# A change to a kernel

A Trainium2 kernel in Tile for eight cores. Each change is traced through the code before it is run; then its result is given, and at the end why.

## The inputs

From the reference program:

~~~python
kernel_name = 'mk_conv_seq_d1_conv_nchw16_fcec8b'
_drawn_inputs = setup_float32
def setup_float32(seed: int = 0):
    np.random.seed(seed)
    _w = jnp.asarray
    def _rec_inputs():
        import jax
        import jax.numpy as jnp
        _gk = jax.random.key(0)
        x = -0.003879 + 1.002 * jax.random.normal(jax.random.fold_in(_gk, 1), (1, 16, 88, 88), jnp.float32)
        return x
    x = _rec_inputs()
    def _L0_conv_setup():
        import jax, jax.numpy as jnp
        import numpy as np
        NMEM, NSEQ, C, WF, HF = (30, 16, 256, 22, 22)
        WL, HL = (88, 88)
        ALPHA = 20.0
        def _bilinear(x, size):
            return jax.image.resize(x, x.shape[:-2] + tuple(size), method='bilinear', antialias=False)
        key = jax.random.key(0)
        k1, k2, k3, k4 = jax.random.split(key, 4)
        return {'test_scores': jax.random.normal(k1, (1, NSEQ, WL, HL), jnp.float32), 'train_labels': jax.random.uniform(k2, (NMEM, NSEQ, WL, HL), jnp.float32), 'test_feat': jax.random.normal(k3, (1, NSEQ, C, WF, HF), jnp.float32), 'train_feats': jax.random.normal(k4, (NMEM, NSEQ, C, WF, HF), jnp.float32), 'softmax_temp': jnp.full((1,), 50.0, jnp.float32)}
    _L0_conv_all = _L0_conv_setup()
    _L0_conv_in = {k: v for k, v in _L0_conv_all.items() if k in ('train_labels', 'test_feat', 'train_feats', 'softmax_temp', )}
    del _L0_conv_all
    return {
        "x": x,
        "L0_conv_train_labels": _L0_conv_in["train_labels"],
        "L0_conv_test_feat": _L0_conv_in["test_feat"],
        "L0_conv_train_feats": _L0_conv_in["train_feats"],
        "L0_conv_softmax_temp": _L0_conv_in["softmax_temp"],
    }
def setup_float32(seed=0):
    import zlib
    import numpy as np
    out = dict(_drawn_inputs(seed))
    spreads = {}
    factors = {'L0_conv_train_labels': 6.938, 'L0_conv_test_feat': 6.713, 'L0_conv_train_feats': 6.945}
    for name, (base, spread) in spreads.items():
        noise = np.random.default_rng([zlib.crc32(name.encode()), seed]).standard_normal(out[name].shape)
        drawn = base * np.exp(spread * noise) if base else spread * noise
        out[name] = jnp.asarray(drawn.astype(out[name].dtype))
    for name, factor in factors.items():
        out[name] = (out[name] * factor).astype(out[name].dtype)
    return out
def setup_inputs():
    return {k: jnp.asarray(v).astype(jnp.bfloat16) for k, v in setup_float32(0).items()}
~~~

## The kernel

This version passes the check below.

~~~python
import ml_dtypes
import numpy as np
import concourse.tile as tile
from concourse import bass, mybir
BF = mybir.dt.bfloat16
F32 = mybir.dt.float32
ACT = mybir.ActivationFunctionType
ALU = mybir.AluOpType
AX = mybir.AxisListType
ET = mybir.EngineType
NM, NS, P2 = 30, 2, 484
NJ = NM * P2
NCH = 114
MA = 26
IB = (0, 110, 228, 356)
BATCHES = ((1, 1, 2, 2, 4, 4, 4, 4, 4, 4), (4, 4, 4, 4, 4, 4, 4, 2))
ALL = ("core_a", "core_b", "hbm")
def input_shard_spec():
    return {
        "x": (None, ALL, None, None),
        "L0_conv_train_labels": (None, ALL, None, None),
        "L0_conv_test_feat": (None, ALL, None, None, None),
        "L0_conv_train_feats": (None, ALL, None, None, None),
    }
def _up_weights():
    u = np.zeros((22, 88), np.float32)
    for Y in range(88):
        src = (Y + 0.5) / 4 - 0.5
        y0 = int(np.floor(src))
        f = src - y0
        u[min(max(y0, 0), 21), Y] += 1 - f
        u[min(max(y0 + 1, 0), 21), Y] += f
    return u
def _row_plan():
    u = _up_weights()
    pairs, mats = [], []
    for x in range(22):
        rows = {}
        for y in range(22):
            i = x * 22 + y
            b = next((b for b in range(4) if IB[b] <= x * 22 and x * 22 + 22 <= IB[b] + 128), None)
            if b is None:
                b = next(b for b in range(4) if IB[b] <= i < IB[b] + 128)
            rows.setdefault(b, []).append((i - IB[b], y))
        out = []
        for b, lst in rows.items():
            m = np.zeros((128, 128), np.float32)
            for r, y in lst:
                m[r, :88] = u[y]
            out.append((b, len(mats)))
            mats.append(m)
        pairs.append(out)
    return pairs, np.stack(mats, 1)
def kernel(tc: tile.TileContext, ins: dict, outs: list) -> None:
    nc = tc.nc
    x_in = ins["x"]
    lab_in = ins["L0_conv_train_labels"]
    te_in = ins["L0_conv_test_feat"]
    tr_in = ins["L0_conv_train_feats"]
    temp_in = ins["L0_conv_softmax_temp"]
    out = outs[0]
    pairs, mats = _row_plan()
    n_mat = mats.shape[1]
    mk = np.zeros((128, NCH, 4), np.float32)
    m_of, straddle = [], []
    for k in range(NCH):
        j = 128 * k + np.arange(128)
        m0 = (128 * k) // P2
        m_of.append(m0)
        last = min(128 * k + 127, NJ - 1)
        straddle.append(last // P2 != m0)
        a = (j < (m0 + 1) * P2).astype(np.float32)
        mk[:, k, 0] = 0.25 * a
        mk[:, k, 1] = a
        mk[:, k, 2] = 0.25 * (1 - a)
        mk[:, k, 3] = 1 - a
    w0 = np.array([0.875, 0.625, 0.375, 0.125], np.float32)
    wx = np.stack([w0 * w0 / 29, 2 * w0 * w0[::-1] / 29, w0[::-1] ** 2 / 29, w0, w0[::-1]])
    wx = np.broadcast_to(wx[None, :, None, :], (128, 5, 23, 4))
    def const(name, a, dt=ml_dtypes.bfloat16):
        return nc.inline_tensor(np.ascontiguousarray(a.astype(dt)), name=name)
    u_d = const("c_up", mats)
    mk_d = const("c_mask", mk)
    id_d = const("c_ident", np.eye(128, dtype=np.float32))
    wx_d = const("c_wx", wx, np.float32)
    with (
        tc.sbuf_pool(name="cst", bufs=1) as cst,
        tc.sbuf_pool(name="feat", bufs=1) as feat,
        tc.sbuf_pool(name="sqp", bufs=2) as sqp,
        tc.sbuf_pool(name="ep", bufs=16) as ep,
        tc.sbuf_pool(name="sm", bufs=1) as sm,
        tc.tile_pool(name="dr", bufs=1, space=bass.MemoryType.DRAM) as drp,
        tc.psum_pool(name="ps", bufs=5) as psp,
        tc.psum_pool(name="acc", bufs=2) as accp,
        tc.psum_pool(name="nrm", bufs=1) as nrmp,
    ):
        te = cst.tile([128, NS, 2, P2], BF, name="te")
        tr = [feat.tile([128, 2, NJ], BF, name=f"tr{s}") for s in range(NS)]
        tcol = cst.tile([128, 1], BF, name="tcol")
        ones = cst.tile([128, 512], BF, name="ones")
        lab = [cst.tile([60, 11, 2, 88], BF, name=f"lab{s}") for s in range(NS)]
        lt = [cst.tile([NCH, 128], BF, name=f"lt{s}") for s in range(NS)]
        lsc = drp.tile([NS, NCH * 128], BF, name="lsc")
        mkt = cst.tile([128, NCH, 4], BF, name="mkt")
        ident = cst.tile([128, 128], BF, name="ident")
        ut = cst.tile([128, n_mat, 128], BF, name="ut")
        wxt = cst.tile([128, 5, 23, 4], F32, name="wxt")
        xs = cst.tile([88, NS, 88], BF, name="xs")
        m20 = cst.tile([128, 1], F32, name="m20")
        rn = [cst.tile([128, NCH], F32, name=f"rn{s}") for s in range(NS)]
        te_src = te_in.rearrange("o s (h c) x y -> c (o s) h (x y)", h=2)
        starts = []
        for s in range(NS):
            m = 0
            starts.append([])
            for n in BATCHES[s]:
                starts[s].append((m, n))
                m += n
        def load(s, g, engs=None):
            m, n = starts[s][g]
            for h in range(2):
                (engs[h] if engs else nc.sync).dma_start(
                    out=tr[s][:, h, m * P2:(m + n) * P2].rearrange("c (m j) -> c m j", m=n),
                    in_=tr_in[m:m + n, s, h * 128:(h + 1) * 128].rearrange("m c x y -> c m (x y)"),
                )
        def load_lab(s, eng):
            for yh in range(2):
                eng.dma_start(
                    out=lab[s][30 * yh:30 * yh + 30],
                    in_=lab_in[:, s, 44 * yh:44 * yh + 44].rearrange("m (y q) x -> m y q x", q=4)[:, :, 1:3, :],
                )
        def lab_down(s):
            t1 = sm.tile([60, 22, 22], BF, name="t1")
            lv = lab[s].rearrange("p y r (x q) -> p (y r) x q", q=4)
            nc.gpsimd.tensor_tensor(out=t1[:], in0=lv[:, :, :, 1], in1=lv[:, :, :, 2], op=ALU.add)
            ld = sm.tile([60, 11, 22], BF, name="ld")
            tv = t1.rearrange("p (y r) x -> p y r x", r=2)
            nc.gpsimd.tensor_tensor(out=ld[:], in0=tv[:, :, 0], in1=tv[:, :, 1], op=ALU.add)
            lv2 = lsc[s, 0:NJ].rearrange("(m h j) -> h m j", m=NM, h=2)
            for yh in range(2):
                nc.sync.dma_start(
                    out=lv2[yh], in_=ld[30 * yh:30 * yh + 30].rearrange("p y x -> p (y x)")
                )
            nc.sync.dma_start(
                out=lt[s][0:113], in_=lsc[s, 0:113 * 128].rearrange("(k j) -> k j", j=128)
            )
            nc.sync.dma_start(out=lt[s][113:114, 0:56], in_=lsc[s:s + 1, 113 * 128:NJ])
        def te_norm(s):
            te2 = sqp.tile([128, 2, P2], BF, name="te2", bufs=1)
            tn = psp.tile([128, 512], F32, name="ps")
            for h in range(2):
                nc.vector.tensor_mul(te2[:, h], te[:, s, h], te[:, s, h])
                nc.tensor.matmul(tn[:, :P2], lhsT=ones[:, :128], rhs=te2[:, h], start=h == 0, stop=h == 1)
            tl = sqp.tile([128, P2], F32, name="tl", bufs=1)
            nc.scalar.activation(tl[:], tn[:, :P2], ACT.Ln)
            rt = sqp.tile([128, P2], F32, name="rt", bufs=1)
            nc.scalar.activation(rt[:], tl[:], ACT.Exp, scale=-0.5)
            ts = cst.tile([128, 2, P2], BF, name=f"ts{s}")
            for h in range(2):
                nc.vector.scalar_tensor_tensor(
                    out=ts[:, h].rearrange("p (x y) -> p x y", x=22),
                    in0=te[:, s, h].rearrange("p (y x) -> p x y", y=22),
                    scalar=tcol[:, 0:1],
                    in1=rt.rearrange("p (y x) -> p x y", y=22),
                    op0=ALU.mult,
                    op1=ALU.mult,
                )
            return ts
        def labels(s):
            lp = nrmp.tile([128, NCH], BF, name="lp", tag="nrm")
            nc.tensor.transpose(lp[:], lt[s][:], ident[:NCH, :NCH])
            lb = sm.tile([128, NCH], BF, name="lb")
            nc.vector.tensor_copy(lb[:], lp[:])
            w = cst.tile([128, NCH, 4], BF, name=f"w{s}")
            mv = mkt.rearrange("p k (a b) -> p k a b", b=2)
            wv = w.rearrange("p k (a b) -> p k a b", b=2)
            for a in range(2):
                nc.vector.tensor_mul(wv[:, :, a, 0], lb[:], mv[:, :, a, 0])
                nc.gpsimd.tensor_copy(wv[:, :, a, 1], mv[:, :, a, 1])
            return w
        def norms(s, c0, c1):
            n = c1 - c0
            a, b = c0 * 128, min(c1 * 128, NJ)
            w = b - a
            sq = sqp.tile([128, 2, 2048], BF, name="sq")
            nc.vector.tensor_mul(sq[:, :, :w], tr[s][:, :, a:b], tr[s][:, :, a:b])
            ss = sqp.tile([128, 2048], BF, name="ss")
            if w < n * 128:
                nc.vector.memset(ss[:, w:n * 128], 1.0)
            nc.vector.tensor_add(ss[:, :w], sq[:, 0, :w], sq[:, 1, :w])
            npt = nrmp.tile([128, 16], F32, name="np", tag="nrm")
            for i in range(n):
                nc.tensor.matmul(
                    npt[:, i:i + 1], lhsT=ss[:, i * 128:(i + 1) * 128], rhs=ones[:, 0:1],
                    start=True, stop=True,
                )
            ln = sm.tile([128, 16], F32, name="ln", bufs=2)
            nc.scalar.activation(ln[:, :n], npt[:, :n], ACT.Ln)
            nc.scalar.activation(rn[s][:, c0:c1], ln[:, :n], ACT.Exp, scale=-0.5)
        ts = [None, None]
        w = [None, None]
        accs = [[None, None], [None, None]]
        ets = {}
        def main_mm(s, k):
            kk = min(128, NJ - 128 * k)
            p = psp.tile([128, 512], F32, name="ps")
            for h in range(2):
                nc.tensor.matmul(
                    p[:kk, :P2], lhsT=tr[s][:, h, k * 128:k * 128 + kk], rhs=ts[s][:, h],
                    start=h == 0, stop=h == 1,
                )
            e = ep.tile([128, P2], BF, name="e")
            nc.scalar.activation(e[:kk], p[:kk, :P2], ACT.Exp, scale=rn[s][:kk, k:k + 1])
            ets[s, k] = e
        k_last = [max(k for k in range(NCH) if m_of[k] < MA), NCH - 1]
        k_first = [0, min(k for k in range(NCH) if (128 * k + 127) // P2 >= MA)]
        def red(s, k):
            kk = min(128, NJ - 128 * k)
            e = ets.pop((s, k))
            segs = [(m_of[k], 0, 2 if straddle[k] else 1)]
            if straddle[k] and m_of[k] + 1 == MA:
                segs = [(MA - 1, 0, 1), (MA, 1, 1)]
            for m0, c0, nmm in segs:
                part = 0 if m0 < MA else 1
                base = m0 - (MA if part else 0)
                if accs[s][part] is None:
                    accs[s][part] = accp.tile([128, 4, 2 * MA], F32, name="acc")
                for b in range(4):
                    nc.tensor.matmul(
                        accs[s][part][:, b, 2 * base:2 * (base + nmm)],
                        lhsT=e[:kk, IB[b]:IB[b] + 128], rhs=w[s][:kk, k, 2 * c0:2 * (c0 + nmm)],
                        start=k == k_first[part] and b == 0, stop=k == k_last[part] and b == 3,
                        skip_group_check=True,
                    )
        snd = [cst.tile([128, 88], BF, name=f"snd{s}") for s in range(NS)]
        st = [{}, {}]
        MB = NM - MA
        def bc(t, a):
            return t[:, a:a + 23].unsqueeze(2).to_broadcast([128, 23, 4])
        def probs(s, part, n):
            av = accs[s][part][:, :, 0:2 * n].rearrange("p b (m t) -> p b m t", t=2)
            rec = sm.tile([128, 4, n], F32, name=f"rec{part}")
            nc.vector.reciprocal(rec[:], av[:, :, :, 1])
            pm = sm.tile([128, 4, n], F32, name=f"pm{part}")
            nc.vector.tensor_mul(pm[:], av[:, :, :, 0], rec[:])
            return pm
        def upsample(v, x0, x1, d, n):
            for x in range(x0, x1):
                pr = pairs[min(max(x - 1, 0), 21)]
                for i, (b, idx) in enumerate(pr):
                    nc.tensor.matmul(
                        v[:, x - x0, :n], lhsT=ut[:, idx], rhs=d[:, b, :n],
                        start=i == 0, stop=i == len(pr) - 1,
                    )
        def tail_a1(s):
            t = st[s]
            pm = probs(s, 0, MA)
            mu = sm.tile([128, 4], F32, name="mu")
            nc.vector.reduce_sum(mu[:], pm[:], axis=AX.X)
            nc.vector.tensor_scalar_mul(mu[:], mu[:], 1.0 / MA)
            mub = sm.tile([128, 4, MB], F32, name="mub")
            nc.vector.tensor_copy(mub[:], mu[:].unsqueeze(2).to_broadcast([128, 4, MB]))
            d = sm.tile([128, 4, MA + 2], BF, name="d")
            nc.vector.tensor_tensor(
                out=d[:, :, :MA], in0=pm[:], in1=mu[:].unsqueeze(2).to_broadcast([128, 4, MA]), op=ALU.subtract
            )
            nc.vector.tensor_copy(d[:, :, MA], mu[:])
            nc.vector.tensor_tensor(out=d[:, :, MA + 1], in0=mu[:], in1=d[:, :, MA], op=ALU.subtract)
            t["mub"], t["d"] = mub, d
        def tail_a2(s):
            t = st[s]
            vs = sm.tile([128, 24, MA + 2], F32, name="vs")
            for half in range(2):
                v = psp.tile([128, 12, MA + 2], F32, name="v", tag="ps")
                upsample(v, 12 * half, 12 * half + 12, t["d"], MA + 2)
                nc.vector.tensor_copy(vs[:, 12 * half:12 * half + 12], v[:])
            va = sm.tile([128, 24, MB + 1], F32, name="va")
            sa = sm.tile([128, 24, MB + 1], F32, name="sa")
            sb = sm.tile([128, 23, MB + 1], F32, name="sb")
            pa = sm.tile([128, 24, MA], F32, name="pa")
            nc.vector.tensor_mul(pa[:], vs[:, :, :MA], vs[:, :, :MA])
            nc.vector.reduce_sum(sa[:, :, MB], pa[:], axis=AX.X)
            pb = sm.tile([128, 23, MA], F32, name="pb")
            nc.vector.tensor_mul(pb[:], vs[:, 0:23, :MA], vs[:, 1:24, :MA])
            nc.vector.reduce_sum(sb[:, :, MB], pb[:], axis=AX.X)
            nc.vector.reduce_sum(va[:, :, MB], vs[:, :, :MA], axis=AX.X)
            M = sm.tile([128, 24], F32, name="M")
            nc.gpsimd.tensor_tensor(out=M[:], in0=vs[:, :, MA], in1=vs[:, :, MA + 1], op=ALU.add)
            q1 = sm.tile([128, 23, 4], F32, name="q1")
            q2 = sm.tile([128, 23, 4], F32, name="q2")
            nc.gpsimd.tensor_tensor(out=q1[:], in0=bc(M, 0), in1=wxt[:, 3], op=ALU.mult)
            nc.gpsimd.tensor_tensor(out=q2[:], in0=bc(M, 1), in1=wxt[:, 4], op=ALU.mult)
            um = sm.tile([128, 23, 4], F32, name="um")
            nc.gpsimd.tensor_tensor(out=um[:], in0=q1[:], in1=q2[:], op=ALU.add)
            t.update(va=va, sa=sa, sb=sb, um=um)
        def tail_b1(s):
            t = st[s]
            pm = probs(s, 1, MB)
            d4 = sm.tile([128, 4, MB], BF, name="d4")
            nc.vector.tensor_sub(d4[:], pm[:], t["mub"][:])
            t["d4"] = d4
        def tail_b2(s):
            t = st[s]
            va, sa, sb = t["va"], t["sa"], t["sb"]
            v = psp.tile([128, 24, MB], F32, name="v4", tag="ps")
            upsample(v, 0, 24, t["d4"], MB)
            nc.vector.tensor_copy(va[:, :, :MB], v[:])
            nc.vector.tensor_mul(sb[:, :, :MB], va[:, 0:23, :MB], va[:, 1:24, :MB])
            nc.gpsimd.tensor_tensor(out=sa[:, :, :MB], in0=va[:, :, :MB], in1=va[:, :, :MB], op=ALU.mult)
            S = sm.tile([128, 24], F32, name="S")
            A = sm.tile([128, 24], F32, name="A")
            B = sm.tile([128, 23], F32, name="B")
            nc.vector.reduce_sum(S[:], va[:], axis=AX.X)
            nc.vector.reduce_sum(B[:], sb[:], axis=AX.X)
            nc.vector.reduce_sum(A[:], sa[:], axis=AX.X)
            def tmp(name):
                return sm.tile([128, 23, 4], F32, name=name)
            u1, u2, us, uq, mean = tmp("u1"), tmp("u2"), tmp("us"), tmp("uq"), tmp("mean")
            nc.gpsimd.tensor_tensor(out=u1[:], in0=bc(S, 0), in1=wxt[:, 3], op=ALU.mult)
            nc.gpsimd.tensor_tensor(out=u2[:], in0=bc(S, 1), in1=wxt[:, 4], op=ALU.mult)
            nc.gpsimd.tensor_tensor(out=us[:], in0=u1[:], in1=u2[:], op=ALU.add)
            o1, o2, o3 = tmp("o1"), tmp("o2"), tmp("o3")
            nc.vector.tensor_mul(o2[:], bc(B, 0), wxt[:, 1])
            nc.vector.tensor_mul(o1[:], bc(A, 0), wxt[:, 0])
            nc.vector.tensor_mul(o3[:], bc(A, 1), wxt[:, 2])
            nc.vector.scalar_tensor_tensor(out=o1[:], in0=o1[:], scalar=1.0, in1=o2[:], op0=ALU.add, op1=ALU.add)
            nc.vector.scalar_tensor_tensor(
                out=uq[:], in0=us[:], scalar=-1.0 / (NM * (NM - 1)), in1=us[:], op0=ALU.mult, op1=ALU.mult
            )
            nc.vector.tensor_add(o1[:], o1[:], o3[:])
            nc.vector.tensor_add(o1[:], o1[:], uq[:])
            r = tmp("r")
            nc.vector.reciprocal(r[:], o1[:])
            nc.vector.scalar_tensor_tensor(
                out=mean[:], in0=us[:], scalar=1.0 / NM, in1=t["um"][:], op0=ALU.mult, op1=ALU.add
            )
            t.update(r=r, mean=mean)
        def tail_b3(s):
            t = st[s]
            c = sm.tile([128, 23, 4], F32, name="c")
            nc.scalar.activation(c[:], t["r"][:], ACT.Exp, scale=20.0, bias=m20[:])
            nc.vector.tensor_mul(c[:], c[:], t["mean"][:])
            nc.vector.tensor_add(
                snd[s][:88], c.rearrange("p k t -> p (k t)")[:88, 2:90], xs[:, s]
            )
        outv = out.rearrange("o (r s) y x -> s y (o r) x", r=8)
        def exchange(s):
            every = cst.tile([128, 8, 88], BF, name=f"every{s}")
            with tc.collective(replica_groups=[list(range(8))], shared_outs=[every[:88]], sems=1) as cc:
                (recv,) = cc.sems
                cc.remote_dma_broadcast_einops(every[:88], snd[s][:88], remote_sem=recv, repeat="R p f -> S p R f")
                cc.wait_inc(recv, 16, acquire=[every[:88]])
            nc.sync.dma_start(out=outv[s], in_=every[:88])
        todo = []
        for s in range(NS):
            prev = 0
            for m, n in starts[s]:
                c1 = NCH if m + n == NM else (m + n) * P2 // 128
                todo.append((s, prev, c1))
                prev = c1
        with tc.manual_schedule(engines={ET.PE, ET.Activation, ET.SP}):
            nc.sync.dma_start(out=te[:, 0, 0], in_=te_src[:, 0, 0])
            nc.scalar.dma_start(out=te[:, 0, 1], in_=te_src[:, 0, 1])
            load(0, 0, (nc.sync, nc.scalar))
            nc.scalar.preload_act_table_set("natural_log_exp_and_others")
            nc.vector.memset(ones[:], 1.0)
            nc.gpsimd.memset(m20[:], -20.0)
            load_lab(0, nc.gpsimd)
            nc.gpsimd.memset(lt[0][96:NCH], 0.0)
            nc.gpsimd.memset(lt[1][96:NCH], 0.0)
            nc.sync.dma_start(out=tcol[:], in_=temp_in[:].unsqueeze(0).to_broadcast([128, 1]))
            load(0, 1)
            load(0, 2)
            nc.sync.dma_start(out=ident[:], in_=id_d[:])
            nc.sync.dma_start(out=mkt[:], in_=mk_d[:])
            load(0, 3)
            lab_down(0)
            nc.sync.dma_start(out=te[:, 1], in_=te_src[:, 1])
            for g in range(4, len(starts[0])):
                load(0, g)
            load_lab(1, nc.sync)
            nc.sync.dma_start(out=ut[:], in_=u_d[:])
            nc.sync.dma_start(out=wxt[:], in_=wx_d[:])
            nc.sync.dma_start(out=xs[:], in_=x_in.rearrange("o s y x -> y (o s) x"))
            for g in range(len(starts[1])):
                load(1, g)
                if g == 0:
                    lab_down(1)
            warm = nrmp.tile([128, 512], F32, name="warm", tag="nrm")
            for i in range(6):
                nc.tensor.matmul(warm[:], lhsT=ones[:, :128], rhs=ones[:], start=True, stop=True)
            ts[0] = te_norm(0)
            norms(*todo[0])
            LAG = 3
            order = [(s, k) for s in range(NS) for k in range(NCH)]
            pend = []
            nxt = 1
            events = {}
            def at(n, f, *a):
                events.setdefault(n, []).append((f, a))
            def set_w(s):
                w[s] = labels(s)
            def set_ts(s):
                ts[s] = te_norm(s)
            at(9, set_w, 0)
            at(60, set_ts, 1)
            at(70, set_w, 1)
            for n, (s, k) in enumerate(order):
                main_mm(s, k)
                pend.append((s, k))
                if nxt < len(todo):
                    s2, a2, b2 = todo[nxt]
                    if n + 1 >= s2 * NCH + a2 - (2 if nxt < 4 else 6):
                        norms(s2, a2, b2)
                        nxt += 1
                for f, a in events.get(n, ()):
                    f(*a)
                reds = 0
                while n >= 11 and len(pend) > LAG and reds < 2:
                    q = pend.pop(0)
                    red(*q)
                    reds += 1
                    if q == (0, k_last[0]):
                        tail_a1(0)
                        at(n + 6, tail_a2, 0)
                    if q == (0, k_last[1]):
                        tail_b1(0)
                        at(n + 5, tail_b2, 0)
                        at(n + 18, tail_b3, 0)
                        at(n + 22, exchange, 0)
                    if q == (1, k_last[0]):
                        tail_a1(1)
                        at(n + 6, tail_a2, 1)
            for q in pend:
                red(*q)
            tail_b1(1)
            tail_b2(1)
            tail_b3(1)
            exchange(1)
~~~

## The check

Each version is built for the chip and then run in the instruction-level simulator with its race detector on. The run must end, and the outputs must be finite and agree with the reference within bounds. A version can fail by a data race, a semaphore race, a deadlock, NaN or inf, wrong values, a read of memory that it has not written, or a refusal by the build. The simulator fills memory that was never written with NaN and refuses most reads of bytes that still belong to an earlier tile. Tile gives a tile its slot at its first write; tiles of one tag take their slots in the order in which the code first writes them, while other ready work may be reordered; a deadlock over slots is found when the kernel is built.

## Change 1, to the kernel above

~~~diff
--- before.py
+++ after.py
@@ -13,7 +13,9 @@
 NCH = 114
 MA = 26
 IB = (0, 110, 228, 356)
-BATCHES = ((1, 1, 2, 2, 4, 4, 4, 4, 4, 4), (4, 4, 4, 4, 4, 4, 4, 2))
+BATCHES = ((1, 1, 1, 1, 1, 1, 1, 1, 2, 4, 4, 4, 4, 4), (4, 4, 4, 4, 4, 4, 4, 2))
+GROUPS = (0, 3, 7, 11, 15, 22, 30, 38, 46, 54, 62, 70, 78, 86, 94, 102, 110, 114)
+T_SAFE_BITS = 0x4270
 ALL = ("core_a", "core_b", "hbm")
 def input_shard_spec():
     return {
@@ -97,16 +99,19 @@
         te = cst.tile([128, NS, 2, P2], BF, name="te")
         tr = [feat.tile([128, 2, NJ], BF, name=f"tr{s}") for s in range(NS)]
         tcol = cst.tile([128, 1], BF, name="tcol")
-        ones = cst.tile([128, 512], BF, name="ones")
+        ones = cst.tile([128, 128], BF, name="ones")
         lab = [cst.tile([60, 11, 2, 88], BF, name=f"lab{s}") for s in range(NS)]
         lt = [cst.tile([NCH, 128], BF, name=f"lt{s}") for s in range(NS)]
         lsc = drp.tile([NS, NCH * 128], BF, name="lsc")
-        mkt = cst.tile([128, NCH, 4], BF, name="mkt")
+        w = [cst.tile([128, NCH, 4], BF, name=f"w{s}") for s in range(NS)]
+        pfb = [cst.tile([128, 4, NM], F32, name=f"pfb{s}") for s in range(NS)]
+        safe = cst.tile([128, 1], F32, name="safe")
         ident = cst.tile([128, 128], BF, name="ident")
         ut = cst.tile([128, n_mat, 128], BF, name="ut")
         wxt = cst.tile([128, 5, 23, 4], F32, name="wxt")
         xs = cst.tile([88, NS, 88], BF, name="xs")
         m20 = cst.tile([128, 1], F32, name="m20")
+        one = cst.tile([128, 1], F32, name="one")
         rn = [cst.tile([128, NCH], F32, name=f"rn{s}") for s in range(NS)]
         te_src = te_in.rearrange("o s (h c) x y -> c (o s) h (x y)", h=2)
         starts = []
@@ -138,67 +143,174 @@
             nc.gpsimd.tensor_tensor(out=ld[:], in0=tv[:, :, 0], in1=tv[:, :, 1], op=ALU.add)
             lv2 = lsc[s, 0:NJ].rearrange("(m h j) -> h m j", m=NM, h=2)
             for yh in range(2):
-                nc.sync.dma_start(
+                nc.gpsimd.dma_start(
                     out=lv2[yh], in_=ld[30 * yh:30 * yh + 30].rearrange("p y x -> p (y x)")
                 )
-            nc.sync.dma_start(
+            nc.gpsimd.dma_start(
                 out=lt[s][0:113], in_=lsc[s, 0:113 * 128].rearrange("(k j) -> k j", j=128)
             )
-            nc.sync.dma_start(out=lt[s][113:114, 0:56], in_=lsc[s:s + 1, 113 * 128:NJ])
-        def te_norm(s):
+            nc.gpsimd.dma_start(out=lt[s][113:114, 0:56], in_=lsc[s:s + 1, 113 * 128:NJ])
+        H = P2 // 2
+        ts = [cst.tile([128, 2, P2], BF, name=f"ts{s}") for s in range(NS)]
+        tn_st = [None, None]
+        def te_squares(s):
             te2 = sqp.tile([128, 2, P2], BF, name="te2", bufs=1)
-            tn = psp.tile([128, 512], F32, name="ps")
             for h in range(2):
                 nc.vector.tensor_mul(te2[:, h], te[:, s, h], te[:, s, h])
-                nc.tensor.matmul(tn[:, :P2], lhsT=ones[:, :128], rhs=te2[:, h], start=h == 0, stop=h == 1)
+            tn_st[s] = te2
+        def te_norm(s):
+            te2 = tn_st[s]
+            rt = sqp.tile([128, P2], F32, name="rt", bufs=1)
             tl = sqp.tile([128, P2], F32, name="tl", bufs=1)
-            nc.scalar.activation(tl[:], tn[:, :P2], ACT.Ln)
-            rt = sqp.tile([128, P2], F32, name="rt", bufs=1)
-            nc.scalar.activation(rt[:], tl[:], ACT.Exp, scale=-0.5)
-            ts = cst.tile([128, 2, P2], BF, name=f"ts{s}")
-            for h in range(2):
-                nc.vector.scalar_tensor_tensor(
-                    out=ts[:, h].rearrange("p (x y) -> p x y", x=22),
-                    in0=te[:, s, h].rearrange("p (y x) -> p x y", y=22),
-                    scalar=tcol[:, 0:1],
-                    in1=rt.rearrange("p (y x) -> p x y", y=22),
-                    op0=ALU.mult,
-                    op1=ALU.mult,
-                )
-            return ts
+            tn = psp.tile([128, 512], F32, name="ps")
+            for a in range(2):
+                c = slice(a * H, a * H + H)
+                for h in range(2):
+                    nc.tensor.matmul(tn[:, c], lhsT=ones[:], rhs=te2[:, h, c], start=h == 0, stop=h == 1)
+            for a in range(2):
+                c = slice(a * H, a * H + H)
+                nc.scalar.activation(tl[:, c], tn[:, c], ACT.Ln)
+                nc.scalar.activation(rt[:, c], tl[:, c], ACT.Exp, scale=-0.5)
+            tn_st[s] = rt
+        def te_scale(s):
+            rt = tn_st[s]
+            for a in range(2):
+                y = slice(11 * a, 11 * a + 11)
+                for h in range(2):
+                    nc.vector.scalar_tensor_tensor(
+                        out=ts[s][:, h].rearrange("p (x y) -> p x y", x=22)[:, :, y],
+                        in0=te[:, s, h].rearrange("p (y x) -> p x y", y=22)[:, :, y],
+                        scalar=tcol[:, 0:1],
+                        in1=rt.rearrange("p (y x) -> p x y", y=22)[:, :, y],
+                        op0=ALU.mult,
+                        op1=ALU.mult,
+                    )
         def labels(s):
             lp = nrmp.tile([128, NCH], BF, name="lp", tag="nrm")
             nc.tensor.transpose(lp[:], lt[s][:], ident[:NCH, :NCH])
             lb = sm.tile([128, NCH], BF, name="lb")
-            nc.vector.tensor_copy(lb[:], lp[:])
-            w = cst.tile([128, NCH, 4], BF, name=f"w{s}")
-            mv = mkt.rearrange("p k (a b) -> p k a b", b=2)
-            wv = w.rearrange("p k (a b) -> p k a b", b=2)
-            for a in range(2):
-                nc.vector.tensor_mul(wv[:, :, a, 0], lb[:], mv[:, :, a, 0])
-                nc.gpsimd.tensor_copy(wv[:, :, a, 1], mv[:, :, a, 1])
-            return w
-        def norms(s, c0, c1):
+            nc.vector.tensor_scalar_mul(lb[:], lp[:], safe[:, 0:1])
+            wn = w[s].rearrange("p k (a b) -> p k a b", b=2)[:, :, :, 0]
+            nc.vector.tensor_mul(wn, wn, lb[:].unsqueeze(2).to_broadcast([128, NCH, 2]))
+        nss = {}
+        def norm_squares(s, g):
+            c0, c1 = GROUPS[g], GROUPS[g + 1]
+            a, b = c0 * 128, min(c1 * 128, NJ)
+            wd = b - a
+            sq = sqp.tile([128, 2, 1024], BF, name="sq")
+            ss = sqp.tile([128, 1024], BF, name="ss", bufs=5)
+            if wd > 512:
+                for h in range(2):
+                    nc.vector.tensor_mul(sq[:, h, :wd], tr[s][:, h, a:b], tr[s][:, h, a:b])
+            else:
+                nc.vector.tensor_mul(sq[:, :, :wd], tr[s][:, :, a:b], tr[s][:, :, a:b])
+            if wd < (c1 - c0) * 128:
+                nc.vector.memset(ss[:, wd:(c1 - c0) * 128], 1.0)
+            nc.vector.tensor_add(ss[:, :wd], sq[:, 0, :wd], sq[:, 1, :wd])
+            nss[s, g] = ss
+        def norm_sums(s, g):
+            ss = nss.pop((s, g))
+            c0, c1 = GROUPS[g], GROUPS[g + 1]
             n = c1 - c0
-            a, b = c0 * 128, min(c1 * 128, NJ)
-            w = b - a
-            sq = sqp.tile([128, 2, 2048], BF, name="sq")
-            nc.vector.tensor_mul(sq[:, :, :w], tr[s][:, :, a:b], tr[s][:, :, a:b])
-            ss = sqp.tile([128, 2048], BF, name="ss")
-            if w < n * 128:
-                nc.vector.memset(ss[:, w:n * 128], 1.0)
-            nc.vector.tensor_add(ss[:, :w], sq[:, 0, :w], sq[:, 1, :w])
-            npt = nrmp.tile([128, 16], F32, name="np", tag="nrm")
+            npt = nrmp.tile([128, 8], F32, name="np", tag="nrm")
             for i in range(n):
                 nc.tensor.matmul(
                     npt[:, i:i + 1], lhsT=ss[:, i * 128:(i + 1) * 128], rhs=ones[:, 0:1],
                     start=True, stop=True,
                 )
-            ln = sm.tile([128, 16], F32, name="ln", bufs=2)
+            ln = sm.tile([128, 8], F32, name="ln", bufs=2)
             nc.scalar.activation(ln[:, :n], npt[:, :n], ACT.Ln)
             nc.scalar.activation(rn[s][:, c0:c1], ln[:, :n], ACT.Exp, scale=-0.5)
-        ts = [None, None]
-        w = [None, None]
+        def true_max_softmax():
+            f = tr[1].rearrange("p h j -> p (h j)")
+            pos = 0
+            def take(n, dt):
+                nonlocal pos
+                size = n * (2 if dt is F32 else 1)
+                v = f[:, pos:pos + size]
+                pos += size + size % 2
+                return v.bitcast(F32) if dt is F32 else v
+            onesf = take(128, F32)
+            ten = take(2 * P2, BF).rearrange("p (h i) -> p h i", h=2)
+            tex = take(2 * P2, BF).rearrange("p (h i) -> p h i", h=2)
+            trm = take(2 * P2, BF).rearrange("p (h i) -> p h i", h=2)
+            sqf = take(2 * P2, F32).rearrange("p (h i) -> p h i", h=2)
+            rrep = take(P2, F32)
+            lrow = take(22 * 2 * 88, BF).rearrange("p (y r x q) -> p (y r) x q", r=2, x=22, q=4)
+            lcol = take(44 * 22, F32).rearrange("p (y r x) -> p y r x", r=2, x=22)
+            lrep = take(P2, F32)
+            lg = take(P2, F32)
+            el = take(P2, F32)
+            rtp = take(4, F32)
+            small = take(4, F32)
+            nc.vector.memset(onesf, 1.0)
+            tf = take(2, F32)
+            nc.vector.tensor_copy(tf[:, 0:1], tcol[:])
+            for s in range(NS):
+                nc.gpsimd.dma_start(out=ten, in_=te_src[:, s])
+                for h in range(2):
+                    nc.vector.tensor_copy(
+                        tex[:, h].rearrange("p (x y) -> p x y", x=22),
+                        ten[:, h].rearrange("p (y x) -> p x y", y=22),
+                    )
+                nc.vector.tensor_mul(sqf, tex, tex)
+                rp = psp.tile([128, 512], F32, name="ps")
+                for b in range(4):
+                    for h in range(2):
+                        nc.tensor.matmul(
+                            rp[:, b:b + 1], lhsT=sqf[:, h, IB[b]:IB[b] + 128], rhs=onesf[:, 0:1],
+                            start=h == 0, stop=h == 1,
+                        )
+                nc.scalar.activation(rtp, rp[:, 0:4], ACT.Ln)
+                nc.scalar.activation(rtp, rtp, ACT.Exp, scale=-0.5)
+                nc.vector.tensor_scalar_mul(rtp, rtp, tf[:, 0:1])
+                for m in range(NM):
+                    nc.gpsimd.dma_start(
+                        out=trm, in_=tr_in[m, s].rearrange("(h c) x y -> c h (x y)", h=2)
+                    )
+                    for r in range(2):
+                        nc.gpsimd.dma_start(
+                            out=lrow.rearrange("p (y r) x q -> p y r (x q)", r=2)[:, :, r],
+                            in_=lab_in[m, s].rearrange("(y q) x -> y q x", q=4)[:, 1 + r]
+                            .unsqueeze(0).to_broadcast([128, 22, 88]),
+                        )
+                    nc.vector.tensor_mul(sqf, trm, trm)
+                    pn = psp.tile([128, 512], F32, name="ps")
+                    for h in range(2):
+                        nc.tensor.matmul(pn[:, :P2], lhsT=onesf, rhs=sqf[:, h], start=h == 0, stop=h == 1)
+                    nc.scalar.activation(rrep, pn[:, :P2], ACT.Ln)
+                    nc.scalar.activation(rrep, rrep, ACT.Exp, scale=-0.5)
+                    nc.vector.tensor_add(
+                        lcol.rearrange("p y r x -> p (y r) x"), lrow[:, :, :, 1], lrow[:, :, :, 2]
+                    )
+                    nc.vector.tensor_add(
+                        lrep.rearrange("p (y x) -> p y x", x=22), lcol[:, :, 0], lcol[:, :, 1]
+                    )
+                    for b in range(4):
+                        dp = psp.tile([128, 512], F32, name="ps")
+                        for h in range(2):
+                            nc.tensor.matmul(
+                                dp[:, :P2], lhsT=tex[:, h, IB[b]:IB[b] + 128], rhs=trm[:, h],
+                                start=h == 0, stop=h == 1,
+                            )
+                        nc.vector.scalar_tensor_tensor(
+                            out=lg, in0=dp[:, :P2], scalar=rtp[:, b:b + 1], in1=rrep,
+                            op0=ALU.mult, op1=ALU.mult,
+                        )
+                        nc.vector.reduce_max(small[:, 0:1], lg, axis=AX.X)
+                        nc.vector.tensor_scalar_mul(small[:, 0:1], small[:, 0:1], -1.0)
+                        nc.scalar.activation(
+                            el, lg, ACT.Exp, bias=small[:, 0:1], accum_out=small[:, 1:2]
+                        )
+                        nc.vector.tensor_mul(lg, el, lrep)
+                        nc.vector.reduce_sum(small[:, 2:3], lg, axis=AX.X)
+                        nc.vector.reciprocal(small[:, 3:4], small[:, 1:2])
+                        nc.vector.scalar_tensor_tensor(
+                            out=pfb[s][:, b, m:m + 1], in0=small[:, 2:3], scalar=0.25, in1=small[:, 3:4],
+                            op0=ALU.mult, op1=ALU.mult,
+                        )
+            nc.vector.memset(tcol[:], 0.0)
+            nc.vector.memset(safe[:], 0.0)
         accs = [[None, None], [None, None]]
         ets = {}
         def main_mm(s, k):
@@ -255,11 +367,15 @@
         def tail_a1(s):
             t = st[s]
             pm = probs(s, 0, MA)
+            nc.vector.tensor_add(pm[:], pm[:], pfb[s][:, :, :MA])
             mu = sm.tile([128, 4], F32, name="mu")
             nc.vector.reduce_sum(mu[:], pm[:], axis=AX.X)
             nc.vector.tensor_scalar_mul(mu[:], mu[:], 1.0 / MA)
             mub = sm.tile([128, 4, MB], F32, name="mub")
-            nc.vector.tensor_copy(mub[:], mu[:].unsqueeze(2).to_broadcast([128, 4, MB]))
+            nc.vector.tensor_tensor(
+                out=mub[:], in0=mu[:].unsqueeze(2).to_broadcast([128, 4, MB]), in1=pfb[s][:, :, MA:],
+                op=ALU.subtract,
+            )
             d = sm.tile([128, 4, MA + 2], BF, name="d")
             nc.vector.tensor_tensor(
                 out=d[:, :, :MA], in0=pm[:], in1=mu[:].unsqueeze(2).to_broadcast([128, 4, MA]), op=ALU.subtract
@@ -304,15 +420,15 @@
             va, sa, sb = t["va"], t["sa"], t["sb"]
             v = psp.tile([128, 24, MB], F32, name="v4", tag="ps")
             upsample(v, 0, 24, t["d4"], MB)
+            nc.scalar.activation(sa[:, :, :MB], v[:], ACT.Square)
             nc.vector.tensor_copy(va[:, :, :MB], v[:])
-            nc.vector.tensor_mul(sb[:, :, :MB], va[:, 0:23, :MB], va[:, 1:24, :MB])
-            nc.gpsimd.tensor_tensor(out=sa[:, :, :MB], in0=va[:, :, :MB], in1=va[:, :, :MB], op=ALU.mult)
             S = sm.tile([128, 24], F32, name="S")
             A = sm.tile([128, 24], F32, name="A")
             B = sm.tile([128, 23], F32, name="B")
+            nc.vector.tensor_mul(sb[:, :, :MB], va[:, 0:23, :MB], va[:, 1:24, :MB])
             nc.vector.reduce_sum(S[:], va[:], axis=AX.X)
+            nc.vector.reduce_sum(A[:], sa[:], axis=AX.X)
             nc.vector.reduce_sum(B[:], sb[:], axis=AX.X)
-            nc.vector.reduce_sum(A[:], sa[:], axis=AX.X)
             def tmp(name):
                 return sm.tile([128, 23, 4], F32, name=name)
             u1, u2, us, uq, mean = tmp("u1"), tmp("u2"), tmp("us"), tmp("uq"), tmp("mean")
@@ -320,25 +436,25 @@
             nc.gpsimd.tensor_tensor(out=u2[:], in0=bc(S, 1), in1=wxt[:, 4], op=ALU.mult)
             nc.gpsimd.tensor_tensor(out=us[:], in0=u1[:], in1=u2[:], op=ALU.add)
             o1, o2, o3 = tmp("o1"), tmp("o2"), tmp("o3")
-            nc.vector.tensor_mul(o2[:], bc(B, 0), wxt[:, 1])
             nc.vector.tensor_mul(o1[:], bc(A, 0), wxt[:, 0])
             nc.vector.tensor_mul(o3[:], bc(A, 1), wxt[:, 2])
-            nc.vector.scalar_tensor_tensor(out=o1[:], in0=o1[:], scalar=1.0, in1=o2[:], op0=ALU.add, op1=ALU.add)
+            nc.vector.tensor_mul(o2[:], bc(B, 0), wxt[:, 1])
+            nc.vector.tensor_add(o1[:], o1[:], o3[:])
             nc.vector.scalar_tensor_tensor(
                 out=uq[:], in0=us[:], scalar=-1.0 / (NM * (NM - 1)), in1=us[:], op0=ALU.mult, op1=ALU.mult
             )
-            nc.vector.tensor_add(o1[:], o1[:], o3[:])
+            nc.vector.tensor_add(o1[:], o1[:], o2[:])
             nc.vector.tensor_add(o1[:], o1[:], uq[:])
-            r = tmp("r")
-            nc.vector.reciprocal(r[:], o1[:])
             nc.vector.scalar_tensor_tensor(
                 out=mean[:], in0=us[:], scalar=1.0 / NM, in1=t["um"][:], op0=ALU.mult, op1=ALU.add
             )
-            t.update(r=r, mean=mean)
+            t.update(var=o1, mean=mean)
         def tail_b3(s):
             t = st[s]
             c = sm.tile([128, 23, 4], F32, name="c")
-            nc.scalar.activation(c[:], t["r"][:], ACT.Exp, scale=20.0, bias=m20[:])
+            nc.scalar.activation(c[:], t["var"][:], ACT.Ln, bias=one[:])
+            nc.scalar.activation(c[:], c[:], ACT.Exp, scale=-1.0)
+            nc.scalar.activation(c[:], c[:], ACT.Exp, scale=20.0, bias=m20[:])
             nc.vector.tensor_mul(c[:], c[:], t["mean"][:])
             nc.vector.tensor_add(
                 snd[s][:88], c.rearrange("p k t -> p (k t)")[:88, 2:90], xs[:, s]
@@ -351,72 +467,83 @@
                 cc.remote_dma_broadcast_einops(every[:88], snd[s][:88], remote_sem=recv, repeat="R p f -> S p R f")
                 cc.wait_inc(recv, 16, acquire=[every[:88]])
             nc.sync.dma_start(out=outv[s], in_=every[:88])
-        todo = []
-        for s in range(NS):
-            prev = 0
-            for m, n in starts[s]:
-                c1 = NCH if m + n == NM else (m + n) * P2 // 128
-                todo.append((s, prev, c1))
-                prev = c1
-        with tc.manual_schedule(engines={ET.PE, ET.Activation, ET.SP}):
-            nc.sync.dma_start(out=te[:, 0, 0], in_=te_src[:, 0, 0])
-            nc.scalar.dma_start(out=te[:, 0, 1], in_=te_src[:, 0, 1])
-            load(0, 0, (nc.sync, nc.scalar))
+        with tc.manual_schedule(engines={ET.PE, ET.Activation, ET.SP, ET.DVE, ET.Pool}):
+            nc.vector.memset(ones[:], 1.0)
+            for h in range(2):
+                nc.sync.dma_start(out=te[:, 0, h], in_=te_src[:, 0, h])
+            load(0, 0)
             nc.scalar.preload_act_table_set("natural_log_exp_and_others")
-            nc.vector.memset(ones[:], 1.0)
+            load_lab(0, nc.gpsimd)
+            nc.sync.dma_start(out=tcol[:], in_=temp_in[:].unsqueeze(0).to_broadcast([128, 1]))
+            nc.vector.memset(safe[:], 1.0)
             nc.gpsimd.memset(m20[:], -20.0)
-            load_lab(0, nc.gpsimd)
-            nc.gpsimd.memset(lt[0][96:NCH], 0.0)
-            nc.gpsimd.memset(lt[1][96:NCH], 0.0)
-            nc.sync.dma_start(out=tcol[:], in_=temp_in[:].unsqueeze(0).to_broadcast([128, 1]))
-            load(0, 1)
-            load(0, 2)
+            nc.gpsimd.memset(one[:], 1.0)
+            for s in range(NS):
+                nc.gpsimd.memset(pfb[s][:], 0.0)
+                nc.gpsimd.memset(lt[s][96:NCH], 0.0)
+            engs = [ET.PE, ET.Activation, ET.DVE, ET.Pool]
+            bits = nc.values_load(
+                temp_in[:].unsqueeze(0).bitcast(mybir.dt.uint16), engines=engs, min_val=0, max_val=65535
+            )
+            unsafe = (bits & 0x7FFF) > T_SAFE_BITS
+            for arm in tc.Switch({e: unsafe for e in engs}, 2):
+                if arm == 1:
+                    true_max_softmax()
+            def keep_warm(n):
+                warm = psp.tile([128, 512], F32, name="warm", tag="ps")
+                for i in range(n):
+                    nc.tensor.matmul(warm[:, :128], lhsT=ones[:], rhs=ones[:], start=True, stop=True)
+            for g in range(1, 3):
+                load(0, g)
             nc.sync.dma_start(out=ident[:], in_=id_d[:])
-            nc.sync.dma_start(out=mkt[:], in_=mk_d[:])
-            load(0, 3)
-            lab_down(0)
+            nc.sync.dma_start(out=w[0][:], in_=mk_d[:])
+            for g in range(3, len(starts[0])):
+                load(0, g)
             nc.sync.dma_start(out=te[:, 1], in_=te_src[:, 1])
-            for g in range(4, len(starts[0])):
-                load(0, g)
             load_lab(1, nc.sync)
+            nc.sync.dma_start(out=w[1][:], in_=mk_d[:])
             nc.sync.dma_start(out=ut[:], in_=u_d[:])
             nc.sync.dma_start(out=wxt[:], in_=wx_d[:])
             nc.sync.dma_start(out=xs[:], in_=x_in.rearrange("o s y x -> y (o s) x"))
             for g in range(len(starts[1])):
                 load(1, g)
-                if g == 0:
-                    lab_down(1)
-            warm = nrmp.tile([128, 512], F32, name="warm", tag="nrm")
-            for i in range(6):
-                nc.tensor.matmul(warm[:], lhsT=ones[:, :128], rhs=ones[:], start=True, stop=True)
-            ts[0] = te_norm(0)
-            norms(*todo[0])
+            lab_down(0)
+            lab_down(1)
+            te_squares(0)
+            keep_warm(12)
+            te_norm(0)
+            norm_squares(0, 0)
+            te_scale(0)
+            norm_sums(0, 0)
+            keep_warm(24)
+            for g in range(1, 5):
+                norm_squares(0, g)
             LAG = 3
             order = [(s, k) for s in range(NS) for k in range(NCH)]
             pend = []
-            nxt = 1
             events = {}
             def at(n, f, *a):
                 events.setdefault(n, []).append((f, a))
-            def set_w(s):
-                w[s] = labels(s)
-            def set_ts(s):
-                ts[s] = te_norm(s)
-            at(9, set_w, 0)
-            at(60, set_ts, 1)
-            at(70, set_w, 1)
+            for s in range(NS):
+                for g in range(len(GROUPS) - 1):
+                    n = s * NCH + GROUPS[g]
+                    if n >= 22:
+                        at(n - 14, norm_squares, s, g)
+                    if n:
+                        at(n - (2 if n < 15 else 4), norm_sums, s, g)
+            W0 = 11
+            at(W0, labels, 0)
+            at(60, te_squares, 1)
+            at(62, te_norm, 1)
+            at(64, te_scale, 1)
+            at(74, labels, 1)
             for n, (s, k) in enumerate(order):
                 main_mm(s, k)
                 pend.append((s, k))
-                if nxt < len(todo):
-                    s2, a2, b2 = todo[nxt]
-                    if n + 1 >= s2 * NCH + a2 - (2 if nxt < 4 else 6):
-                        norms(s2, a2, b2)
-                        nxt += 1
                 for f, a in events.get(n, ()):
                     f(*a)
                 reds = 0
-                while n >= 11 and len(pend) > LAG and reds < 2:
+                while n >= W0 + 1 and len(pend) > LAG and reds < 2:
                     q = pend.pop(0)
                     red(*q)
                     reds += 1
@@ -426,8 +553,8 @@
                     if q == (0, k_last[1]):
                         tail_b1(0)
                         at(n + 5, tail_b2, 0)
-                        at(n + 18, tail_b3, 0)
-                        at(n + 22, exchange, 0)
+                        at(n + 12, tail_b3, 0)
+                        at(n + 16, exchange, 0)
                     if q == (1, k_last[0]):
                         tail_a1(1)
                         at(n + 6, tail_a2, 1)
~~~

### Trace

1. The hunks, in order.
- Constants: `BATCHES[0]` recut, `GROUPS` and `T_SAFE_BITS` added.
- Tiles: `ones` narrows to 128 columns; `mkt` goes; `w`, `pfb`, `safe`, `one` and `ts` become up-front `cst` tiles.
- `lab_down`: its DMAs move from SP to Pool.
- `te_norm` splits into `te_squares`, `te_norm`, `te_scale`; `labels` multiplies `w` in place; `norms` splits into `norm_squares` (`sq`, and `ss` with five buffers) and `norm_sums` (`nrm`).
- `true_max_softmax` uses `tr[1]` as scratch and tag `ps`.
- Tails: `pfb` added; `Square` on ScalarE; the reciprocal becomes Ln/Exp.
- Schedule: DVE and Pool become manual; `values_load` and `tc.Switch` are new; the events are rebuilt.

2. Batches: eight 1s, one 2 and five 4s give 8+2+20 = 30, so all of `tr[0]` is loaded. Group widths in chunks are 3,4,4,4,7, then eights from 22 to 110, then 4. The largest is 8*128 = 1024, which fits `sq`, `ss` and `npt[128, 8]`. The last group has a=14080, b=14520, wd=440; `nc.vector.memset(ss[:, wd:(c1 - c0) * 128], 1.0)` fills 440..511, so its fourth matmul reads 384..511 fully written.

3. Can five `ss` slots deadlock now that DVE is in order? Group 0 is squared and summed before the loop. Groups 1 to 4 are squared next: four pending. Sums run at n=1, 5, 9, 11. Squares for group 5 run at 22-14 = 8, when 3 and 4 are pending, making three. In the middle, group 7 (38) squares at 24 and sums at 34; group 8 squares at 32: two pending. At the seam, squares fall at 96 (s0 g16), 100, 103, 107, 111, 115, and sums at 106, 110, 113, 117, 121: at most three. No allocation reaches a sixth live tile, and every sum follows its square.

4. Is `rn` written before use? The Exp of `main_mm` at n=3 needs group 1, summed after `main_mm` 1. n=15 needs group 4, summed at 11; n=22 needs group 5, at 18; n=114 needs s1 g0, at 110. ScalarE executes its queue in order, and Tile tracks the dependency. Closed for each boundary.

5. `ones` now has 128 columns. Remaining readers are `ones[:]`, `ones[:, 0:1]` and `rhs=ones[:]` into `warm[:, :128]`. None asks for column 128 or above. The rest of `warm` is unwritten and nothing reads it.

6. `te_norm`: both column halves lie in one bank. Half 0 runs start then stop; half 1's start then clears written bits over the bank. The Trainium skill's PSUM page says `first_mm` clears bits, not data, so the finished half 0 stays. Half 1 then overwrites and accumulates its own columns. ScalarE reads after all four matmuls. `y` slices 0..10 and 11..21 cover 22 rows, and 11*22 = 242 = H, so `te_scale` reads exactly the written `rt` halves. `te2`, `tl` and `rt` are reused at n=60..64, after their s=0 readers.

7. `w[s]` is filled from `mk_d` by SP. `wn` selects entries 0 and 2, holding 0.25a and 0.25(1-a); entries 1 and 3 remain masks. `lb` carries the transpose times `safe`, which is 1.0. This equals the old `w`. `labels(0)` runs at n=11, and the first `red` at n=12. By then 13 `e` tiles exist of 16. Thereafter up to two pops a trip reduce the backlog to three, so PE's in-order wait on an `e` slot always points to an earlier `red`.

8. Pool order: `load_lab(0)`, memsets, Switch, `lab_down(0)`, `lab_down(1)`. The second waits for `lab[1]`, loaded on SP before any `load(1, g)`. `t1` and `ld` wait on Pool's own earlier operations and DMAs. The DRAM write of `lsc` precedes its read in code and Tile orders both. Does Pool's early wait block anything needed by SP? `load(1, g)` needs only the Switch to finish with `tr[1]`, and the Switch precedes `lab_down` in Pool's order. No cycle closes.

9. Which arm runs? The temperature 50.0 in bf16 is 0x4248. `unsafe = (bits & 0x7FFF) > T_SAFE_BITS` compares it with 0x4270 (60.0): false, so arm 0, which is empty. The implementation of `values_load` and `tc.Switch` is not printed; nothing shown contradicts these calls. `pfb` was zeroed and `safe`, `tcol` were set before the Switch, so the skipped arm leaves no unwritten operand.

10. The arm must still build. Scratch elements: 256 + 3*968 + 1936 + 968 + 3872 + 1936 + 3*968 + 8 + 8 + 4 = 14796, below 29040. Every F32 start is at an even bf16 index, hence 4-byte aligned. `lrow` is 22*2*22*4 = 3872. fp32 matmul pairs are `sqf` with `onesf`, the bf16 pair is `tex` with `trm`, each at most 484 columns. No Pool compute operand is in PSUM and no DMA touches it. Each DVE operation has at most one PSUM tensor. A broadcast DMA has 128*22 = 2816 short rows from GpSimd, and the arm is not executed. Closed on the printed lines.

11. `tr[1]` is first written inside a skipped arm and later by `load(1, g)`. Could a later reader see unwritten bytes? `load(1, g)` covers 0..29 for both halves, and `norm_squares(1, ...)` and `main_mm(1, ...)` are its only readers after the Switch. The bytes that they read come from those loads.

12. PSUM slots: 5 + 2 + 1 = 8 banks. Outside the arm and the tails, `ps` hands out warm, `tn`, warm, then `p` tiles and, among them at n=62, the `tn` of s=1, each released by an earlier ScalarE read. The `acc` tile of s=1 part 0 follows `probs(0, 0)`, and part 1 follows `probs(0, 1)`. `nrm` at n=11 takes `np` then `lp`, in event order. All consumers stand earlier in their engines' orders.

13. `tail_b2`: ScalarE `Square` and DVE `tensor_copy` both read `v`. Concurrent reads of one bank would collide on the PSUM page's account; Tile serializes two engines on the same bank within a tensor, so they are ordered. `sa` column MB comes from `tail_a2`, columns 0..3 from the Square, before `reduce_sum(A[:], ...)`.

14. Values: o1 was 1 + o2 + wA0 + wA1 + uq; it is now that without 1, and `bias=one[:]` restores it. exp(-ln(1+var)) is 1/(1+var), then exp(20r-20). An error near 1e-5 in r moves the factor by about 2e-4, which bf16 output hides. Padding partitions have zero `ut` columns, giving var 0 and no NaN. `one` is set by Pool early. `pfb` zeros leave `pm` and `mub` unchanged.

15. Event ends: `tail_a1(0)` at 101, `tail_a2` at 107; `tail_b1(0)` at 116, b2 at 121, b3 at 128, exchange at 132. For s=1, a1 at 215 and a2 at 221, before 227. Every `st` entry exists when read. Pool meets `exchange(0)` in the same place on all cores, after its own `us`, and no core's send waits on later Pool work.

16. SBUF: `ones` loses 768 bytes, `mkt` 912, `sq` 8192; `ss` gains 2048, `pfb` 960, and the small tiles little. The total falls.

17. No fault follows. The riskiest access is the reuse of `tr[1]` across the Switch, closed by `load(1, g)` rewriting every byte that s=1 reads; the residual doubt is the unprinted Switch machinery. The forecast is a pass.

Verdict before the run: it passes the check (chance of passing: 80 in 100).

### Result

The version passed the check.

## Why change 1 passed

A near version deadlocked:

~~~text
concourse.bass_interp.DeadlockException: Deadlock detected!
Tile np_3617 (needed by I-3618, InstMatmult from kernel.py::217) is waiting for a slot of tag 'nrm' of pool 'nrm' (bufs=1); all of that tag's slots are held by warm_3515.
Tile ss_3727 (needed by I-3730, InstTensorTensor from kernel.py::209) is waiting for a slot of tag 'ss' (without tag= or offset=, a tile's tag is its name) of pool 'sqp' (bufs=5); all of that tag's slots are held by ss_3610, ss_3649, ss_3653, ss_3657, ss_3661.
If the tiles on a line above must be live at the same time, raise bufs= for their tag or give some of them another tag.
[cut]
~~~

From that version to this one:

~~~diff
--- before.py
+++ after.py
@@ -490,6 +490,6 @@
                 if arm == 1:
                     true_max_softmax()
-            warm = nrmp.tile([128, 512], F32, name="warm", tag="nrm")
             def keep_warm(n):
+                warm = psp.tile([128, 512], F32, name="warm", tag="ps")
                 for i in range(n):
                     nc.tensor.matmul(warm[:, :128], lhsT=ones[:], rhs=ones[:], start=True, stop=True)
~~~

The easiest place to break is the one-slot PSUM tag `nrm`. PE is under `tc.manual_schedule`, so its matmuls keep code order: `keep_warm(12)`, `te_norm(0)`, `norm_sums(0, 0)`, `keep_warm(24)`. In the near version one `warm` tile of tag `nrm` served both calls. Its slot frees only after its last access, in `keep_warm(24)`, yet `np` of `norm_sums(0, 0)` needs that slot for matmuls standing earlier on PE. The message shows this: `np_3617` waits, and `warm_3515` holds the only `nrm` slot.

The `ss` line follows from it. Without the sums, five `ss` tiles stay held, by count groups 0 to 4. The sixth request is then likely the group 5 squares at n=8.

The passing version has `warm = psp.tile([128, 512], F32, name="warm", tag="ps")` inside `keep_warm`. Each call gets its own tile among five slots, and no access to it follows that call's matmuls, so `nrm` is left to `np` and `lp`.

The starting kernel also put `warm` in `nrm`, but its six matmuls all preceded `norms(*todo[0])`.

The deciding rule, slot order on a manually ordered engine, comes from the message and the stated slot behaviour of Tile. The near version produced no program.

On a chip. No chip run of this version is shown, and a pass in the simulator leaves that open.

The trace in hindsight. The forecast was right. Step 12 came nearest to the deciding place: it put `warm` in `ps` and left `nrm` to `np` and `lp`, but never asked what a `warm` spanning both `keep_warm` calls would do. Its words "each released by an earlier ScalarE read" are false for `warm`: nothing reads it, and its slot frees after its own matmuls. Step 3's count holds: four `ss` tiles are pending when the loop starts, and from the sum at n=1 on at most three. Step 7 names the wrong engine for the wait on an `e` slot: the first write of `e` is the Exp of `main_mm` on ScalarE, so that wait is ScalarE's; its conclusion that the wait points to an earlier `red` stands. Step 9 left the unprinted Switch machinery open; the pass settles that it builds and that the run with temperature 50.0 is right. The values of the other arm are not run.

To carry over. When a scratch PSUM tile is filled in separate bursts on a manually ordered engine, check that no other tile of the same one-slot tag is first written between its first and last access.
